# Cross-attention kernel with hand-placed semaphores: ordering of the RMS sum-of-squares activations on ScalarE, and removal of a build-time print

A Trainium2 kernel in raw Bass, reviewed for correctness before it was run.

## The reference

~~~python
import numpy as np
import jax
import jax.numpy as jnp
def _softmax(x, axis=-1):
    return jax.nn.softmax(x, axis=axis)
def _gelu(x):
    return jax.nn.gelu(x, approximate=True)
def _silu(x):
    return jax.nn.silu(x)
def _sigmoid(x):
    return jax.nn.sigmoid(x)
def _layernorm(x, axis=-1, eps=1e-05):
    m = jnp.mean(x, axis=axis, keepdims=True)
    v = jnp.var(x, axis=axis, keepdims=True)
    return (x - m) / jnp.sqrt(v + eps)
def _scatter_add(tgt, idx, src, axis=0):
    return tgt.at[idx].add(src)
def _segment_sum(src, seg, n):
    return jax.ops.segment_sum(src, seg, n)
kernel_name = 'mk_xattn_seq_d1_seqx_r4_2e50fa'
def setup_inputs(seed: int=0):
    np.random.seed(seed)
    _w = jnp.asarray
    def _rec_inputs():
        import jax
        import jax.numpy as jnp
        _rk = jax.random.key(seed)
        x = -0.000125 + 0.9999 * jax.random.normal(jax.random.fold_in(_rk, 1), (8, 512, 512), jnp.float32)
        _lenS = 512 - jax.random.randint(jax.random.fold_in(_rk, 7), (8,), 0, max(1, 512 // 4) + 1, jnp.int32)
        _lenS2 = 1601 - jax.random.randint(jax.random.fold_in(_rk, 8), (8,), 0, max(1, 1601 // 4) + 1, jnp.int32)
        _ctx_1024P = jax.random.normal(jax.random.fold_in(_rk, 11), (8, 16, 256), jnp.float32)
        _ctx_1024c = jax.random.dirichlet(jax.random.fold_in(_rk, 511), 0.3 * jnp.ones((16,), jnp.float32), (8, 1601))
        _ctx_1024t = jnp.einsum('bsk,bkd->bsd', _ctx_1024c, _ctx_1024P)
        _ctx_1024t = _ctx_1024t * jax.lax.rsqrt(jnp.mean(jnp.square(_ctx_1024t)) + 1e-12) * 0.953939
        ctx_1024 = 4.13588e-05 + 0.999923 * (_ctx_1024t + 0.3 * jax.random.normal(jax.random.fold_in(_rk, 611), (8, 1601, 256), jnp.float32))
        return (x, ctx_1024)
    x, ctx_1024 = _rec_inputs()
    def _L0_xattn_setup():
        import jax, jax.numpy as jnp
        import numpy as np
        EPS = 1e-06
        def _rmsnorm(x, w):
            var = jnp.mean(jnp.square(x), axis=-1, keepdims=True)
            return x * jax.lax.rsqrt(var + EPS) * w
        key = jax.random.key(seed)
        ks = jax.random.split(key, 6)
        B, N, M = (4, 1024, 512)
        d_model, memory_dim = (512, 256)
        hidden_states = jax.random.normal(ks[0], (B, N, d_model), dtype=jnp.float32)
        memory = jax.random.normal(ks[1], (B, M, memory_dim), dtype=jnp.float32)
        W_mem = jax.random.normal(ks[2], (d_model, memory_dim), dtype=jnp.float32) / np.sqrt(memory_dim)
        W_gate = jax.random.normal(ks[3], (d_model, 2 * d_model), dtype=jnp.float32) / np.sqrt(2 * d_model)
        b_gate = jax.random.normal(ks[4], (d_model,), dtype=jnp.float32) * 0.01
        norm_w = jnp.ones((d_model,), dtype=jnp.float32)
        return {'hidden_states': hidden_states, 'memory': memory, 'W_mem': W_mem, 'W_gate': W_gate, 'b_gate': b_gate, 'norm_w': norm_w}
    _L0_xattn_all = _L0_xattn_setup()
    _L0_xattn_in = {k: v for k, v in _L0_xattn_all.items() if k in ('W_mem', 'W_gate', 'b_gate', 'norm_w')}
    del _L0_xattn_all
    return {'x': x, 'ctx_1024': ctx_1024, 'L0_xattn_W_mem': _L0_xattn_in['W_mem'], 'L0_xattn_W_gate': _L0_xattn_in['W_gate'], 'L0_xattn_b_gate': _L0_xattn_in['b_gate'], 'L0_xattn_norm_w': _L0_xattn_in['norm_w']}
def reference(x, ctx_1024, L0_xattn_W_mem, L0_xattn_W_gate, L0_xattn_b_gate, L0_xattn_norm_w):
    import jax
    import jax.numpy as jnp
    def _L0_xattn_ref(hidden_states, memory, W_mem, W_gate, b_gate, norm_w):
        import jax, jax.numpy as jnp
        import numpy as np
        EPS = 1e-06
        def _rmsnorm(x, w):
            var = jnp.mean(jnp.square(x), axis=-1, keepdims=True)
            return x * jax.lax.rsqrt(var + EPS) * w
        D = hidden_states.shape[-1]
        memory_proj = jnp.einsum('bme,de->bmd', memory, W_mem)
        scores = jnp.einsum('bnd,bmd->bnm', hidden_states, memory_proj) / jnp.sqrt(jnp.float32(D))
        attn = jax.nn.softmax(scores, axis=-1)
        memory_context = jnp.einsum('bnm,bmd->bnd', attn, memory_proj)
        gate_input = jnp.concatenate([hidden_states, memory_context], axis=-1)
        gate = jax.nn.sigmoid(jnp.einsum('bnf,df->bnd', gate_input, W_gate) + b_gate)
        fused = hidden_states + gate * memory_context
        return _rmsnorm(fused, norm_w)
    x = _L0_xattn_ref(x, ctx_1024, L0_xattn_W_mem, L0_xattn_W_gate, L0_xattn_b_gate, L0_xattn_norm_w)
    return x
_drawn_inputs = setup_inputs
def setup_inputs(seed=0):
    import zlib
    import numpy as np
    out = dict(_drawn_inputs(seed))
    spreads = {'L0_xattn_norm_w': (1.0, 0.2)}
    factors = {'L0_xattn_b_gate': 51.813}
    for name, (base, spread) in spreads.items():
        noise = np.random.default_rng([zlib.crc32(name.encode()), seed]).standard_normal(out[name].shape)
        drawn = base * np.exp(spread * noise) if base else spread * noise
        out[name] = jnp.asarray(drawn.astype(out[name].dtype))
    for name, factor in factors.items():
        out[name] = (out[name] * factor).astype(out[name].dtype)
    return out
~~~

## The kernel before

This version failed with a data race:

~~~text
RaceCondition: Single-core race (core 0)
WRITE(squares_out) without proper synchronization with prior op WRITE(squares_out) which is Activation instruction #133, but this WRITE is only synchronized with Activation instructions through #131.
Prior Instruction I-1999 : ACT Activation wait:S[fused_done]>=R[Activation_tmp_1946] out=[dt.float32@squares_out_set:[[512, 128], [1, 512]], dt.float32@sq_sum_set+2:[[4, 128], [1, 1]]] in=[dt.float32@fused_set+1024:[[2048, 128], [1, 512]], 0, 1, 0] func=ActivationFunctionType.Square  update:S[squares_done]++1
Current Instruction I-2009 : ACT Activation wait:S[fused_done]>=R[Activation_tmp_1959] out=[dt.float32@squares_out_set:[[512, 128], [1, 512]], dt.float32@sq_sum_set+3:[[4, 128], [1, 1]]] in=[dt.float32@fused_set+1536:[[2048, 128], [1, 512]], 0, 1, 0] func=ActivationFunctionType.Square  update:S[squares_done]++1
~~~

~~~python
from contextlib import ExitStack
import concourse.bass as bass
from concourse import mybir
ALU = mybir.AluOpType
ACT = mybir.ActivationFunctionType
AX = mybir.AxisListType
F32 = mybir.dt.float32
F32R = mybir.dt.float32r
I32 = mybir.dt.int32
P = 128
EPS = 1e-6
RSQRT_MAGIC = float(0x5F3759DF)
NEWTON_STEPS = 3
def xattn_kernel(nc: bass.Bass, x, mem, w, wg, b_gate, norm_w, out):
    B, N, D = x.shape
    _, M, C = mem.shape
    NT = N // P
    DT = D // P
    CT = C // P
    MT = -(-M // P)
    LAST = M - (MT - 1) * P
    MP = -(-MT // 2)
    TMP_RING = 4
    LO_RING = 6
    assert N == 512 and D == 512 and C == 256 and MT % 2 == 1
    def rows(t):
        return P if t < MT - 1 else LAST
    with ExitStack() as ctx:
        def sb(name, shape, dt=F32):
            return ctx.enter_context(nc.sbuf_tensor(name, shape, dt))
        def sem(name):
            return ctx.enter_context(nc.semaphore(name))
        s_offset = -(-nc.sbuf_base // 32) * 32
        s = sb("s", [P, MT, N])
        p_hi = nc.alloc_sbuf_tensor_at("p_hi", [P, MT, N], F32R, offset=s_offset)
        p_tmp = sb("p_tmp", [P, TMP_RING, N])
        p_lo = sb("p_lo", [P, LO_RING, N], F32R)
        mem_raw = sb("mem_raw", [P, MT, C])
        mem_hi = sb("mem_hi", [P, MT, C], F32R)
        mem_lo = sb("mem_lo", [P, MT, C], F32R)
        mt_hi = sb("mt_hi", [P, 2, CT, 2 * P], F32R)
        mt_lo = sb("mt_lo", [P, 2, CT, 2 * P], F32R)
        x_raw = sb("x_raw", [P, NT, D])
        xt_hi = sb("xt_hi", [P, DT, N], F32R)
        xt_lo = sb("xt_lo", [P, DT, N], F32R)
        q_hi = sb("q_hi", [P, CT, N], F32R)
        q_lo = sb("q_lo", [P, CT, N], F32R)
        u_hi = sb("u_hi", [P, CT, N], F32R)
        u_lo = sb("u_lo", [P, CT, N], F32R)
        gate = sb("gate", [P, NT, D])
        fused = sb("fused", [P, NT, D])
        squares_out = sb("squares_out", [P, D])
        x_again = sb("x_again", [P, 2, D])
        w_hi = sb("w_hi", [P, DT, C], F32R)
        w_lo = sb("w_lo", [P, DT, C], F32R)
        wt_hi = sb("wt_hi", [P, CT, D], F32R)
        wt_lo = sb("wt_lo", [P, CT, D], F32R)
        wg1t_hi = sb("wg1t_hi", [P, DT, D], F32R)
        wg1t_lo = sb("wg1t_lo", [P, DT, D], F32R)
        v_hi = sb("v_hi", [P, CT, D], F32R)
        v_lo = sb("v_lo", [P, CT, D], F32R)
        bias_rows = sb("bias_rows", [P, D])
        norm_rows = sb("norm_rows", [P, D])
        run = sb("run", [P, N])
        max_rows = sb("max_rows", [P, N])
        psum_rows = sb("psum_rows", [P, N])
        diag = sb("diag", [P, NT, P])
        ident = sb("ident", [P, P])
        ones = sb("ones", [P, P])
        col_max = sb("col_max", [P, NT])
        r_sum = sb("r_sum", [P, NT])
        r_half = sb("r_half", [P, NT])
        sq_sum = sb("sq_sum", [P, NT])
        mean_sq = sb("mean_sq", [P, NT])
        r_rms = sb("r_rms", [P, NT])
        nw_a = sb("nw_a", [P, NT])
        nw_b = sb("nw_b", [P, NT])
        w_raw = x_again[:, :, :].rearrange("p a (k c) -> p (a k) c", c=C)
        wg_raw = [
            (gate, fused)[i // 2][:, 2 * (i % 2) : 2 * (i % 2) + 2, :].rearrange("p a f -> p (a f)")
            for i in range(DT)
        ]
        bank = [ctx.enter_context(nc.psum_tensor(f"bank{i}", [P, 512], F32)) for i in range(8)]
        U_BANK, S_BANK, G_BANK, CTX_BANK = 0, 2, 4, 6
        def s_bank(t):
            return bank[S_BANK + t % 3]
        def mt_bank(p):
            return bank[5 + p % 2]
        in_x, in_w, in_wg, in_rows = sem("in_x"), sem("in_w"), sem("in_wg"), sem("in_rows")
        in_mem = [sem(f"in_mem{p}") for p in range(MP)]
        in_x_again = [sem(f"in_x_again{i}") for i in range(2)]
        stored = [sem(f"stored{j}") for j in range(NT)]
        cleared, ready_ident, ready_ones, ready_pad = (
            sem("cleared"), sem("ready_ident"), sem("ready_ones"), sem("ready_pad"))
        w_split_hi, w_split_lo = sem("w_split_hi"), sem("w_split_lo")
        pe_wt, wt_split_hi, wt_split_lo = sem("pe_wt"), sem("wt_split_hi"), sem("wt_split_lo")
        pe_mt, pe_s, pe_max_t, pe_max_rows = sem("pe_mt"), sem("pe_s"), sem("pe_max_t"), sem("pe_max_rows")
        pe_sum, pe_ctx, pe_g, pe_gx = sem("pe_sum"), sem("pe_ctx"), sem("pe_g"), sem("pe_gx")
        pe_xt, pe_q, pe_u = sem("pe_xt"), sem("pe_q"), sem("pe_u")
        s_copied, mt_has_hi, mem_has_hi = sem("s_copied"), sem("mt_has_hi"), sem("mem_has_hi")
        exp_done, p_has_hi, xt_has_hi = sem("exp_done"), sem("p_has_hi"), sem("xt_has_hi")
        q_has_hi, u_has_hi, max_copied = sem("q_has_hi"), sem("u_has_hi"), sem("max_copied")
        ctx_copied, tanh_done, squares_done = sem("ctx_copied"), sem("tanh_done"), sem("squares_done")
        run_done, mt_has_lo, mem_has_lo = sem("run_done"), sem("mt_has_lo"), sem("mem_has_lo")
        col_max_done, diag_done, shifted = sem("col_max_done"), sem("diag_done"), sem("shifted")
        p_has_lo, xt_has_lo, q_has_lo = sem("p_has_lo"), sem("xt_has_lo"), sem("q_has_lo")
        u_has_lo, gx_done, r_first, r_done = sem("u_has_lo"), sem("gx_done"), sem("r_first"), sem("r_done")
        z_done, gated, fused_done = sem("z_done"), sem("gated"), sem("fused_done")
        newton, out_done = sem("newton"), sem("out_done")
        p_added = sem("p_added")
        NEWTON_OPS = 2 + 3 * NEWTON_STEPS
        WG1T, WG2T, V, WT = range(0, 4), range(4, 8), range(8, 10), range(10, 12)
        X_AT = [6, 7, 9, 11]
        def weight_bank(g):
            return bank[4 + g % 4]
        print("SBUFLEFT", nc.sbuf_bytes_remaining)
        block = ctx.enter_context(nc.Block())
        @block.sync
        def _(sp):
            def load_x(b):
                sp.dma_start(x_raw[:, :, :], x[b].rearrange("(t p) d -> p t d", p=P)).then_inc(in_x, 16)
            def load_mem(b, p):
                if p < MP - 1:
                    src = mem[b, 2 * p * P : (2 * p + 2) * P, :].rearrange("(t p) c -> p t c", p=P)
                    sp.dma_start(mem_raw[:, 2 * p : 2 * p + 2, :], src).then_inc(in_mem[p], 16)
                else:
                    sp.dma_start(mem_raw[0:LAST, MT - 1, :], mem[b, (MT - 1) * P : M, :]).then_inc(in_mem[p], 16)
            def load_x_again(b, j):
                sp.dma_start(x_again[:, j % 2, :], x[b, j * P : (j + 1) * P, :]).then_inc(in_x_again[j % 2], 16)
            def store(b, j):
                sp.wait_ge(out_done, NT * b + j + 1)
                sp.dma_start(out[b, j * P : (j + 1) * P, :], fused[:, j, :]).then_inc(stored[j], 16)
            def finish_io(b):
                for j in range(2, NT):
                    sp.wait_ge(fused_done, NT * b + j - 1)
                    load_x_again(b, j)
                for j in range(NT):
                    store(b, j)
            def iteration(b, first, last):
                if not last:
                    sp.wait_ge(pe_xt, DT * (b + 1))
                    if first:
                        sp.wait_ge(pe_wt, V[-1] + 1)
                    load_x(b + 1)
                if not first:
                    sp.wait_ge(fused_done, NT * (b - 1))
                    load_x_again(b - 1, 0)
                    load_x_again(b - 1, 1)
                if not last:
                    for p in range(MP):
                        sp.wait_ge(pe_mt, MP * b + p + 1)
                        sp.wait_ge(mem_has_lo, MP * b + p + 1)
                        load_mem(b + 1, p)
                if not first:
                    finish_io(b - 1)
            load_x(0)
            sp.dma_start(w_raw, w.rearrange("(k p) c -> p k c", p=P)).then_inc(in_w, 16)
            load_mem(0, 0)
            load_mem(0, 1)
            load_mem(0, 2)
            for i in range(DT):
                sp.dma_start(wg_raw[i], wg[i * P : (i + 1) * P, :]).then_inc(in_wg, 16)
            sp.wait_ge(ready_pad, 1)
            for p in range(3, MP):
                load_mem(0, p)
            sp.dma_start(bias_rows[:, :], b_gate.partition_broadcast(P)).then_inc(in_rows, 16)
            sp.dma_start(norm_rows[:, :], norm_w.partition_broadcast(P)).then_inc(in_rows, 16)
            for p in range(MP):
                sp.wait_ge(pe_mt, p + 1)
                sp.wait_ge(mem_has_lo, p + 1)
                load_mem(1, p)
            sp.wait_ge(pe_wt, V[-1] + 1)
            load_x(1)
            with sp.Fori(1, B - 1) as b:
                iteration(b, False, False)
            iteration(B - 1, False, True)
            sp.wait_ge(fused_done, NT * (B - 1))
            load_x_again(B - 1, 0)
            load_x_again(B - 1, 1)
            finish_io(B - 1)
            for j in range(NT):
                sp.wait_ge(stored[j], 16 * B)
        @block.tensor
        def _(pe):
            def product(dst, terms):
                n = len(terms)
                for i, (a_hi, a_lo, b_hi, b_lo) in enumerate(terms):
                    nc.tensor.matmul(dst, a_hi, b_hi, start=(i == 0), stop=False)
                    nc.tensor.matmul(dst, a_hi, b_lo, start=False, stop=False)
                    last = nc.tensor.matmul(dst, a_lo, b_hi, start=False, stop=(i == n - 1))
                return last
            def transpose_x(b, k):
                if k >= 2:
                    pe.wait_ge(xt_has_lo, DT * b + k - 1)
                for j in range(NT):
                    last = nc.tensor.transpose(
                        bank[CTX_BANK + k % 2][:, j * P : (j + 1) * P], x_raw[:, j, k * P : (k + 1) * P], ident[:, :])
                last.then_inc(pe_xt, 1)
            def query(b, c):
                product(bank[S_BANK + c][:, :], [
                    (w_hi[:, k, c * P : (c + 1) * P], w_lo[:, k, c * P : (c + 1) * P], xt_hi[:, k, :], xt_lo[:, k, :])
                    for k in range(DT)]).then_inc(pe_q, 1)
            def transpose_mem(b, p):
                pe.wait_ge(in_mem[p], 16 * (b + 1))
                if p >= 2:
                    pe.wait_ge(mt_has_lo, MP * b + p - 1)
                for c in range(CT):
                    for t in range(2 * p, min(2 * p + 2, MT)):
                        at = c * 2 * P + (t % 2) * P
                        last = nc.tensor.transpose(
                            mt_bank(p)[:, at : at + P], mem_raw[:, t, c * P : (c + 1) * P], ident[:, :])
                last.then_inc(pe_mt, 1)
            def score(b, t):
                p, m = t // 2, (t % 2) * P
                pe.wait_ge(mt_has_lo, MP * b + p + 1)
                if t >= 3:
                    pe.wait_ge(s_copied, MT * b + t - 2)
                r = rows(t)
                product(s_bank(t)[0:r, :], [
                    (mt_hi[:, p % 2, c, m : m + r], mt_lo[:, p % 2, c, m : m + r], q_hi[:, c, :], q_lo[:, c, :])
                    for c in range(CT)]).then_inc(pe_s, 1)
            def scores(b):
                pe.wait_ge(q_has_lo, CT * (b + 1))
                for p in range(MP):
                    for t in range(2 * p, min(2 * p + 2, MT)):
                        score(b, t)
                    if p + 2 < MP:
                        transpose_mem(b, p + 2)
            def transpose_max(b):
                pe.wait_ge(run_done, (MT - 1) * (b + 1))
                pe.wait_ge(s_copied, MT * (b + 1))
                for j in range(NT):
                    last = nc.tensor.transpose(
                        bank[S_BANK][:, j * P : (j + 1) * P], run[:, j * P : (j + 1) * P], ident[:, :])
                last.then_inc(pe_max_t, 1)
            def spread_max(b, first):
                pe.wait_ge(diag_done, b + 1)
                if not first:
                    pe.wait_ge(r_done, b)
                nc.tensor.matmul(bank[S_BANK + 1][:, :], ones[:, :], diag[:, :, :].rearrange("p a n -> p (a n)"),
                                 start=True, stop=True).then_inc(pe_max_rows, 1)
            def row_sums(b, behind_scores):
                pe.wait_ge(p_added, (MT - 1) * (b + 1))
                if behind_scores:
                    pe.wait_ge(s_copied, MT * (b + 1) + MT - 2)
                else:
                    pe.wait_ge(gx_done, NT * (b + 1))
                for j in range(NT):
                    last = nc.tensor.matmul(bank[S_BANK + 1][:, j : j + 1], psum_rows[:, j * P : (j + 1) * P],
                                            ones[:, 0:1], start=True, stop=True)
                last.then_inc(pe_sum, 1)
            def context(b, j, behind_scores):
                if j == 0:
                    pe.wait_ge(u_has_lo, CT * (b + 1))
                    if behind_scores:
                        pe.wait_ge(mt_has_lo, MP * (b + 2))
                        pe.wait_ge(s_copied, MT * (b + 1) + MT - 1)
                if j >= 2:
                    pe.wait_ge(ctx_copied, NT * b + j - 1)
                n = slice(j * P, (j + 1) * P)
                product(bank[CTX_BANK + j % 2][:, :], [
                    (u_hi[:, c, n], u_lo[:, c, n], wt_hi[:, c, :], wt_lo[:, c, :]) for c in range(CT)
                ]).then_inc(pe_ctx, 1)
                if j >= 2:
                    pe.wait_ge(z_done, NT * b + j - 1)
                product(bank[G_BANK + j % 2][:, :], [
                    (u_hi[:, c, n], u_lo[:, c, n], v_hi[:, c, :], v_lo[:, c, :]) for c in range(CT)
                ]).then_inc(pe_g, 1)
            def gate_x(b, j):
                if j == 0:
                    pe.wait_ge(col_max_done, b + 1)
                elif j == 1:
                    pe.wait_ge(max_copied, b + 1)
                else:
                    pe.wait_ge(gx_done, NT * b + j - 1)
                n = slice(j * P, (j + 1) * P)
                product(bank[S_BANK + j % 2][:, :], [
                    (xt_hi[:, k, n], xt_lo[:, k, n], wg1t_hi[:, k, :], wg1t_lo[:, k, :]) for k in range(DT)
                ]).then_inc(pe_gx, 1)
            def weighted(b, t):
                pe.wait_ge(p_has_lo, MT * b + t + 1)
                r = rows(t)
                for c in range(CT):
                    cs = slice(c * P, (c + 1) * P)
                    dst = bank[U_BANK + c][:, :]
                    nc.tensor.matmul(dst, mem_hi[0:r, t, cs], p_hi[0:r, t, :], start=(t == 0), stop=False)
                    nc.tensor.matmul(dst, mem_hi[0:r, t, cs], p_lo[0:r, t % LO_RING, :], start=False, stop=False)
                    last = nc.tensor.matmul(dst, mem_lo[0:r, t, cs], p_hi[0:r, t, :], start=False, stop=(t == MT - 1))
                last.then_inc(pe_u, 1)
            def weights(g):
                if g >= 8:
                    pe.wait_ge(wt_split_hi, g - 3)
                elif g >= 4:
                    pe.wait_ge(wt_split_lo, g - 3)
                dst = weight_bank(g)
                if g in V:
                    pe.wait_ge(wt_split_hi, WG2T[-1] + 1)
                    c = g - V[0]
                    for k in range(DT):
                        last = nc.tensor.matmul(dst[:, :], w_raw[:, k, c * P : (c + 1) * P], x_raw[:, k, :],
                                                start=(k == 0), stop=(k == DT - 1))
                else:
                    for i in range(DT):
                        if g in WT:
                            src = w_raw[:, i, (g - WT[0]) * P : (g - WT[0] + 1) * P]
                        else:
                            src = wg_raw[i][:, g * P : (g + 1) * P]
                        last = nc.tensor.transpose(dst[:, i * P : (i + 1) * P], src, ident[:, :])
                last.then_inc(pe_wt, 1)
            def iteration(b, first, last):
                scores(b)
                if first:
                    pe.wait_ge(in_wg, 16 * DT)
                    pe.wait_ge(mt_has_lo, MP)
                    pe.wait_ge(s_copied, MT - 1)
                    for g in WG1T:
                        weights(g)
                    transpose_max(b)
                    for g in WG2T:
                        weights(g)
                    weights(V[0])
                    spread_max(b, first)
                    for g in [V[1], *WT]:
                        weights(g)
                    pe.wait_ge(wt_split_lo, len(WG1T))
                else:
                    row_sums(b - 1, True)
                    context(b - 1, 0, True)
                    transpose_max(b)
                    context(b - 1, 1, True)
                    spread_max(b, first)
                    context(b - 1, 2, True)
                    context(b - 1, 3, True)
                for j in range(NT):
                    gate_x(b, j)
                if not last:
                    pe.wait_ge(in_x, 16 * (b + 2))
                    if first:
                        pe.wait_ge(wt_split_lo, 8)
                    else:
                        pe.wait_ge(ctx_copied, NT * b)
                    transpose_x(b + 1, 0)
                    transpose_x(b + 1, 1)
                if not first:
                    pe.wait_ge(u_has_lo, CT * b)
                pe.wait_ge(mem_has_lo, MP * (b + 1))
                for t in range(MT):
                    weighted(b, t)
                    if t in (3, 6) and not last:
                        transpose_x(b + 1, 1 + t // 3)
                    if t == 9 and not last:
                        pe.wait_ge(xt_has_lo, DT * (b + 2))
                        pe.wait_ge(gx_done, NT * (b + 1))
                        for c in range(CT):
                            query(b + 1, c)
                        if not first:
                            pe.wait_ge(z_done, NT * b)
                        transpose_mem(b + 1, 0)
                        transpose_mem(b + 1, 1)
            pe.wait_ge(ready_ident, 1)
            pe.wait_ge(ready_ones, 1)
            pe.wait_ge(ready_pad, 1)
            pe.wait_ge(in_x, 16)
            for k in range(DT):
                transpose_x(0, k)
            pe.wait_ge(w_split_lo, 1)
            pe.wait_ge(xt_has_lo, DT)
            for c in range(CT):
                query(0, c)
            transpose_mem(0, 0)
            transpose_mem(0, 1)
            iteration(0, True, False)
            with pe.Fori(1, B - 1) as b:
                iteration(b, False, False)
            iteration(B - 1, False, True)
            row_sums(B - 1, False)
            for j in range(NT):
                context(B - 1, j, False)
        @block.scalar
        def _(act):
            def copy(dst, src):
                return nc.scalar.activation(dst, src, ACT.Copy)
            def mt_hi_part(b, p):
                act.wait_ge(pe_mt, MP * b + p + 1)
                if p >= 2:
                    act.wait_ge(pe_s, MT * b + 2 * p - 2)
                elif not (isinstance(b, int) and b == 0):
                    act.wait_ge(pe_s, MT * b)
                n = 2 * P if p < MP - 1 else P
                copy(mt_hi[:, p % 2, :, 0:n], mt_bank(p)[:, :].rearrange("p (c m) -> p c m", c=CT)[:, :, 0:n]
                     ).then_inc(mt_has_hi, 1)
            def mem_hi_part(b, p, first):
                if p == 0 and not first:
                    act.wait_ge(pe_u, MT * b)
                act.wait_ge(in_mem[p], 16 * (b + 1))
                ts = slice(2 * p, min(2 * p + 2, MT))
                copy(mem_hi[:, ts, :], mem_raw[:, ts, :]).then_inc(mem_has_hi, 1)
            def copy_s(b, t):
                act.wait_ge(pe_s, MT * b + t + 1)
                copy(s[0 : rows(t), t, :], s_bank(t)[0 : rows(t), :]).then_inc(s_copied, 1)
            def exp(b, t, first):
                act.wait_ge(shifted, MT * b + t + 1)
                if t >= TMP_RING:
                    act.wait_ge(p_has_lo, MT * b + t - TMP_RING + 1)
                    act.wait_ge(p_added, (MT - 1) * b + max(t - TMP_RING, 1))
                elif not first:
                    act.wait_ge(p_has_lo, MT * b)
                    act.wait_ge(p_added, (MT - 1) * b)
                r = rows(t)
                nc.scalar.activation(p_tmp[0:r, t % TMP_RING, :], s[0:r, t, :], ACT.Exp,
                                     scale=float(D) ** -0.5).then_inc(exp_done, 1)
            def p_hi_part(b, t):
                act.wait_ge(exp_done, MT * b + t + 1)
                r = rows(t)
                copy(p_hi[0:r, t, :], p_tmp[0:r, t % TMP_RING, :]).then_inc(p_has_hi, 1)
            def softmax(b, t, first):
                if t < MT:
                    exp(b, t, first)
                if t >= 1:
                    p_hi_part(b, t - 1)
            def copy_max(b):
                act.wait_ge(pe_max_rows, b + 1)
                if not (isinstance(b, int) and b == 0):
                    act.wait_ge(shifted, MT * b)
                copy(max_rows[:, :], bank[S_BANK + 1][:, :]).then_inc(max_copied, 1)
            def copy_ctx(b, j):
                act.wait_ge(pe_ctx, NT * b + j + 1)
                if j == 0:
                    act.wait_ge(r_done, b + 1)
                if not (isinstance(b, int) and b == 0):
                    act.wait_ge(stored[j], 16 * b)
                nc.scalar.activation(fused[:, j, :], bank[CTX_BANK + j % 2][:, :], ACT.Copy,
                                     scale=r_half[:, j : j + 1]).then_inc(ctx_copied, 1)
            def tanh(b, j):
                act.wait_ge(z_done, NT * b + j + 1)
                nc.scalar.activation(gate[:, j, :], gate[:, j, :], ACT.Tanh, scale=0.5).then_inc(tanh_done, 1)
            def squares(b, j):
                act.wait_ge(fused_done, NT * b + j + 1)
                nc.scalar.activation(squares_out[:, :], fused[:, j, :], ACT.Square,
                                     accum_out=sq_sum[:, j : j + 1]).then_inc(squares_done, 1)
            def xt_hi_part(b, k, first):
                act.wait_ge(pe_xt, DT * b + k + 1)
                if k == 0 and not first:
                    act.wait_ge(pe_gx, NT * b)
                copy(xt_hi[:, k, :], bank[CTX_BANK + k % 2][:, :]).then_inc(xt_has_hi, 1)
            def q_hi_part(b, c):
                act.wait_ge(pe_q, CT * b + c + 1)
                copy(q_hi[:, c, :], bank[S_BANK + c][:, :]).then_inc(q_has_hi, 1)
            def u_hi_part(b, c):
                act.wait_ge(pe_u, MT * (b + 1))
                copy(u_hi[:, c, :], bank[U_BANK + c][:, :]).then_inc(u_has_hi, 1)
            def weights(g):
                act.wait_ge(pe_wt, g + 1)
                if g in WG1T:
                    dst = wg1t_hi[:, g - WG1T[0], :]
                elif g in WG2T:
                    dst = x_raw[:, g - WG2T[0], :]
                elif g in WT:
                    dst = wt_hi[:, g - WT[0], :]
                else:
                    dst = v_hi[:, g - V[0], :]
                copy(dst, weight_bank(g)[:, :]).then_inc(wt_split_hi, 1)
            def iteration(b, first, last):
                for p in range(MP):
                    for t in range(2 * p, min(2 * p + 2, MT)):
                        copy_s(b, t)
                    if p + 2 < MP:
                        mt_hi_part(b, p + 2)
                    mem_hi_part(b, p, first)
                if first:
                    for g in [*WG1T, *WG2T]:
                        weights(g)
                    copy_max(b)
                    for t in range(MT + 1):
                        softmax(b, t, first)
                        if t < 4:
                            weights(V[0] + t)
                        if not last and t - 1 in X_AT:
                            xt_hi_part(b + 1, X_AT.index(t - 1), False)
                        if not last and t == 12:
                            q_hi_part(b + 1, 0)
                            q_hi_part(b + 1, 1)
                else:
                    copy_ctx(b - 1, 0)
                    tanh(b - 1, 0)
                    copy_ctx(b - 1, 1)
                    copy_max(b)
                    tanh(b - 1, 1)
                    for t in range(MT + 1):
                        softmax(b, t, first)
                        if t == 1:
                            copy_ctx(b - 1, 2)
                        if t == 2:
                            tanh(b - 1, 2)
                            copy_ctx(b - 1, 3)
                        if t == 3:
                            tanh(b - 1, 3)
                        if t in (2, 4, 6, 7):
                            squares(b - 1, (2, 4, 6, 7).index(t))
                        if not last and t - 1 in X_AT:
                            xt_hi_part(b + 1, X_AT.index(t - 1), False)
                        if not last and t == 13:
                            q_hi_part(b + 1, 0)
                            q_hi_part(b + 1, 1)
                if not last:
                    mt_hi_part(b + 1, 0)
                    mt_hi_part(b + 1, 1)
                for c in range(CT):
                    u_hi_part(b, c)
            act.wait_ge(in_w, 16)
            copy(w_hi[:, :, :], w_raw).then_inc(w_split_hi, 1)
            for k in range(DT):
                xt_hi_part(0, k, True)
            for c in range(CT):
                q_hi_part(0, c)
            act.wait_ge(ready_pad, 1)
            mt_hi_part(0, 0)
            mt_hi_part(0, 1)
            iteration(0, True, False)
            with act.Fori(1, B - 1) as b:
                iteration(b, False, False)
            iteration(B - 1, False, True)
            for j in range(NT):
                copy_ctx(B - 1, j)
                tanh(B - 1, j)
                if j >= 1:
                    squares(B - 1, j - 1)
            squares(B - 1, NT - 1)
        @block.vector
        def _(dve):
            def lo_part(dst, src, hi):
                return nc.vector.tensor_tensor(dst, src, hi.bitcast(F32), ALU.subtract)
            def running_max(b, t):
                dve.wait_ge(s_copied, MT * b + t + 1)
                r = rows(t)
                if t == 1:
                    a = s[0:r, 0, :]
                else:
                    a = run[0:r, :]
                    dve.wait_ge(run_done, (MT - 1) * b + t - 1)
                nc.vector.tensor_tensor(run[0:r, :], a, s[0:r, t, :], ALU.max).then_inc(run_done, 1)
            def mt_lo_part(b, p):
                dve.wait_ge(mt_has_hi, MP * b + p + 1)
                n = 2 * P if p < MP - 1 else P
                lo_part(mt_lo[:, p % 2, :, 0:n], mt_bank(p)[:, :].rearrange("p (c m) -> p c m", c=CT)[:, :, 0:n],
                        mt_hi[:, p % 2, :, 0:n]).then_inc(mt_has_lo, 1)
            def mem_lo_part(b, p):
                dve.wait_ge(mem_has_hi, MP * b + p + 1)
                ts = slice(2 * p, min(2 * p + 2, MT))
                lo_part(mem_lo[:, ts, :], mem_raw[:, ts, :], mem_hi[:, ts, :]).then_inc(mem_has_lo, 1)
            def reduce_max(b):
                dve.wait_ge(pe_max_t, b + 1)
                nc.vector.tensor_reduce(col_max[:, :], bank[S_BANK][:, :].rearrange("p (a n) -> p a n", a=NT),
                                        AX.X, ALU.max).then_inc(col_max_done, 1)
                dve.wait_ge(col_max_done, b + 1)
                nc.vector.tensor_tensor(diag[:, :, :], ident[:, :].unsqueeze(1).broadcast_to([P, NT, P]),
                                        col_max[:, :].unsqueeze(2).broadcast_to([P, NT, P]),
                                        ALU.mult).then_inc(diag_done, 1)
            def shift(b, t):
                if t == 0:
                    dve.wait_ge(max_copied, b + 1)
                r = rows(t)
                nc.vector.tensor_tensor(s[0:r, t, :], s[0:r, t, :], max_rows[0:r, :],
                                        ALU.subtract).then_inc(shifted, 1)
            def p_lo_part(b, t):
                dve.wait_ge(p_has_hi, MT * b + t + 1)
                if t >= LO_RING:
                    dve.wait_ge(pe_u, MT * b + t - LO_RING + 1)
                r = rows(t)
                lo_part(p_lo[0:r, t % LO_RING, :], p_tmp[0:r, t % TMP_RING, :], p_hi[0:r, t, :]).then_inc(p_has_lo, 1)
            def softmax(b, t):
                if t + 2 < MT:
                    shift(b, t + 2)
                p_lo_part(b, t)
            def add_bias(b, j, first):
                dve.wait_ge(pe_gx, NT * b + j + 1)
                if not first:
                    dve.wait_ge(gated, NT * (b - 1) + j + 1)
                nc.vector.tensor_tensor(gate[:, j, :], bank[S_BANK + j % 2][:, :], bias_rows[:, :],
                                        ALU.add).then_inc(gx_done, 1)
            def xt_lo_part(b, k):
                dve.wait_ge(xt_has_hi, DT * b + k + 1)
                lo_part(xt_lo[:, k, :], bank[CTX_BANK + k % 2][:, :], xt_hi[:, k, :]).then_inc(xt_has_lo, 1)
            def q_lo_part(b, c):
                dve.wait_ge(q_has_hi, CT * b + c + 1)
                lo_part(q_lo[:, c, :], bank[S_BANK + c][:, :], q_hi[:, c, :]).then_inc(q_has_lo, 1)
            def u_lo_part(b, c):
                dve.wait_ge(u_has_hi, CT * b + c + 1)
                lo_part(u_lo[:, c, :], bank[U_BANK + c][:, :], u_hi[:, c, :]).then_inc(u_has_lo, 1)
            def reciprocal(b):
                dve.wait_ge(pe_sum, b + 1)
                nc.vector.reciprocal(r_sum[:, :], bank[S_BANK + 1][:, 0:NT]).then_inc(r_first, 1)
                dve.wait_ge(r_first, b + 1)
                nc.vector.tensor_scalar(r_half[:, :], r_sum[:, :], 0.5, None, ALU.mult).then_inc(r_done, 1)
            def gate_input(b, j):
                dve.wait_ge(pe_g, NT * b + j + 1)
                nc.vector.scalar_tensor_tensor(gate[:, j, :], bank[G_BANK + j % 2][:, :], r_sum[:, j : j + 1],
                                               gate[:, j, :], ALU.mult, ALU.add).then_inc(z_done, 1)
            def gate_ctx(b, j):
                dve.wait_ge(tanh_done, NT * b + j + 1)
                dve.wait_ge(ctx_copied, NT * b + j + 1)
                nc.vector.scalar_tensor_tensor(fused[:, j, :], gate[:, j, :], 1.0, fused[:, j, :],
                                               ALU.add, ALU.mult).then_inc(gated, 1)
            def add_x(b, j):
                dve.wait_ge(gated, NT * b + j + 1)
                dve.wait_ge(in_x_again[j % 2], 16 * (2 * b + j // 2 + 1))
                nc.vector.tensor_tensor(fused[:, j, :], fused[:, j, :], x_again[:, j % 2, :],
                                        ALU.add).then_inc(fused_done, 1)
            def rms(b):
                count = [NEWTON_OPS * b]
                def link(instruction):
                    count[0] = count[0] + 1
                    instruction.then_inc(newton, 1)
                    dve.wait_ge(newton, count[0])
                dve.wait_ge(squares_done, NT * (b + 1))
                link(nc.vector.tensor_scalar(mean_sq[:, :], sq_sum[:, :], 1.0 / D, EPS, ALU.mult, ALU.add))
                link(nc.vector.tensor_scalar(r_rms[:, :].bitcast(I32), mean_sq[:, :].bitcast(I32), -0.5, RSQRT_MAGIC,
                                             ALU.mult, ALU.add))
                for _ in range(NEWTON_STEPS):
                    link(nc.vector.tensor_tensor(nw_a[:, :], r_rms[:, :], mean_sq[:, :], ALU.mult))
                    link(nc.vector.scalar_tensor_tensor(nw_b[:, :], nw_a[:, :], -0.5, r_rms[:, :], ALU.mult, ALU.mult))
                    link(nc.vector.scalar_tensor_tensor(r_rms[:, :], nw_b[:, :], 1.5, r_rms[:, :], ALU.add, ALU.mult))
            def output(b, j):
                nc.vector.scalar_tensor_tensor(fused[:, j, :], fused[:, j, :], r_rms[:, j : j + 1], norm_rows[:, :],
                                               ALU.mult, ALU.mult).then_inc(out_done, 1)
            def weights(g):
                dve.wait_ge(wt_split_hi, g + 1)
                if g in WG1T:
                    hi, lo = wg1t_hi[:, g - WG1T[0], :], wg1t_lo[:, g - WG1T[0], :]
                elif g in WT:
                    hi, lo = wt_hi[:, g - WT[0], :], wt_lo[:, g - WT[0], :]
                else:
                    hi, lo = v_hi[:, g - V[0], :], v_lo[:, g - V[0], :]
                lo_part(lo, weight_bank(g)[:, :], hi).then_inc(wt_split_lo, 1)
            def iteration(b, first, last):
                for p in range(MP):
                    for t in range(2 * p, min(2 * p + 2, MT)):
                        if t >= 1:
                            running_max(b, t)
                    if p + 2 < MP:
                        mt_lo_part(b, p + 2)
                    mem_lo_part(b, p)
                if first:
                    dve.wait_ge(in_rows, 32)
                    for g in WG1T:
                        weights(g)
                    reduce_max(b)
                    shift(b, 0)
                    shift(b, 1)
                    for t in range(MT):
                        softmax(b, t)
                        if t < 4:
                            weights(V[0] + t)
                        if 2 <= t < 2 + NT:
                            add_bias(b, t - 2, first)
                        if t in X_AT:
                            xt_lo_part(b + 1, X_AT.index(t))
                else:
                    reciprocal(b - 1)
                    gate_input(b - 1, 0)
                    reduce_max(b)
                    gate_ctx(b - 1, 0)
                    add_x(b - 1, 0)
                    gate_input(b - 1, 1)
                    shift(b, 0)
                    shift(b, 1)
                    for t in range(MT):
                        if t < 2:
                            gate_input(b - 1, t + 2)
                        if t in (0, 2, 4):
                            gate_ctx(b - 1, 1 + t // 2)
                        if 2 <= t < 2 + NT:
                            add_bias(b, t - 2, first)
                        if t in (1, 3, 5):
                            add_x(b - 1, (t + 1) // 2)
                        softmax(b, t)
                        if not last and t in X_AT:
                            xt_lo_part(b + 1, X_AT.index(t))
                        if t == 8:
                            rms(b - 1)
                    for j in range(NT):
                        output(b - 1, j)
                if not last:
                    q_lo_part(b + 1, 0)
                    q_lo_part(b + 1, 1)
                    mt_lo_part(b + 1, 0)
                    mt_lo_part(b + 1, 1)
                for c in range(CT):
                    u_lo_part(b, c)
            nc.vector.memset(ones[:, :], 1.0).then_inc(ready_ones, 1)
            nc.vector.memset(mem_raw[:, MT - 1, :], 0.0).then_inc(ready_pad, 1)
            dve.wait_ge(w_split_hi, 1)
            lo_part(w_lo[:, :, :], w_raw, w_hi[:, :, :]).then_inc(w_split_lo, 1)
            for k in range(DT):
                xt_lo_part(0, k)
            for c in range(CT):
                q_lo_part(0, c)
            mt_lo_part(0, 0)
            mt_lo_part(0, 1)
            iteration(0, True, False)
            with dve.Fori(1, B - 1) as b:
                iteration(b, False, False)
            iteration(B - 1, False, True)
            reciprocal(B - 1)
            for j in range(NT):
                gate_input(B - 1, j)
                if j >= 1:
                    gate_ctx(B - 1, j - 1)
                    add_x(B - 1, j - 1)
            gate_ctx(B - 1, NT - 1)
            add_x(B - 1, NT - 1)
            rms(B - 1)
            for j in range(NT):
                output(B - 1, j)
        @block.gpsimd
        def _(pool):
            def add_p(b, t, first):
                pool.wait_ge(exp_done, MT * b + t + 1)
                r = rows(t)
                if t == 1:
                    if not first:
                        pool.wait_ge(pe_sum, b)
                    a = p_tmp[0:r, 0, :]
                else:
                    pool.wait_ge(p_added, (MT - 1) * b + t - 1)
                    a = psum_rows[0:r, :]
                nc.gpsimd.tensor_tensor(psum_rows[0:r, :], a, p_tmp[0:r, t % TMP_RING, :], ALU.add).then_inc(p_added, 1)
            nc.gpsimd.memset(ident[:, :], 0.0).then_inc(cleared, 1)
            pool.wait_ge(cleared, 1)
            nc.gpsimd.affine_select(out=ident[:, :], in_=ident[:, :], compare_op=ALU.not_equal, fill=1.0, base=0,
                                    pattern=[[-1, P]], channel_multiplier=1).then_inc(ready_ident, 1)
            for t in range(1, MT):
                add_p(0, t, True)
            with pool.Fori(1, B) as b:
                for t in range(1, MT):
                    add_p(b, t, False)
_INS = ["x", "ctx_1024", "L0_xattn_W_mem", "L0_xattn_W_gate", "L0_xattn_b_gate", "L0_xattn_norm_w"]
_OUTS = [((8, 512, 512), "float32")]
def kernel(**inputs):
    import numpy as _np
    import concourse.bacc as _bacc
    from concourse import mybir as _mybir
    from concourse.bass_utils import run_bass_kernel_spmd as _run
    nc = _bacc.Bacc("TRN2", target_bir_lowering=False, num_devices=1, dynamic_dma_scratch_size=1024)
    arrays, args = {}, []
    for name in _INS:
        a = _np.ascontiguousarray(inputs[name])
        arrays[f"in_{name}_dram"] = a
        args.append(nc.dram_tensor(f"in_{name}_dram", a.shape, _mybir.dt.from_np(a.dtype), kind="ExternalInput").ap())
    for i, (shape, dtype) in enumerate(_OUTS):
        dt = _mybir.dt.from_np(_np.dtype(dtype))
        args.append(nc.dram_tensor(f"out_{i}_dram", shape, dt, kind="ExternalOutput").ap())
    xattn_kernel(nc, *args)
    r = _run(nc, [arrays], core_ids=[0])
    return r.results[0]["out_0_dram"]
~~~

## The change

The kernel runs eight batches of gated cross-attention with RMS normalisation. It is software-pipelined across the engines, so the gating and normalisation of batch b-1 overlap the softmax of batch b. The four `squares` activations of a batch share one discard buffer, `squares_out`, and each leaves its row sum in its own column of `sq_sum`. The change makes each activation after a batch's first wait for the previous one's completion before it overwrites the shared buffer. It also drops a leftover print.

~~~diff
--- before.py
+++ after.py
@@ -112,9 +112,8 @@
         WG1T, WG2T, V, WT = range(0, 4), range(4, 8), range(8, 10), range(10, 12)
         X_AT = [6, 7, 9, 11]
         def weight_bank(g):
             return bank[4 + g % 4]
-        print("SBUFLEFT", nc.sbuf_bytes_remaining)
         block = ctx.enter_context(nc.Block())
         @block.sync
         def _(sp):
             def load_x(b):
@@ -435,8 +434,10 @@
                 act.wait_ge(z_done, NT * b + j + 1)
                 nc.scalar.activation(gate[:, j, :], gate[:, j, :], ACT.Tanh, scale=0.5).then_inc(tanh_done, 1)
             def squares(b, j):
                 act.wait_ge(fused_done, NT * b + j + 1)
+                if j >= 1:
+                    act.wait_ge(squares_done, NT * b + j)
                 nc.scalar.activation(squares_out[:, :], fused[:, j, :], ACT.Square,
                                      accum_out=sq_sum[:, j : j + 1]).then_inc(squares_done, 1)
             def xt_hi_part(b, k, first):
                 act.wait_ge(pe_xt, DT * b + k + 1)
~~~

## The check

The check is the build for the chip, then a run in the instruction-level simulator with its race detector on. The run must end, and the outputs must be finite and agree with the reference within bounds. The ways it can end:

A. it passes
B. a data race: two accesses to the same memory (SBUF, PSUM or DRAM) that nothing orders, a PSUM bank conflict among them
C. a semaphore race: a wait that different increments can meet, or an increment or clear that is not ordered with a wait and can change what the wait sees
D. deadlock or hang: instructions wait on each other for ever, whether the build finds the cycle, the simulator stops, or the run times out
E. NaN or inf turns up in an output or on the way
F. wrong values: finite, but they differ from the reference by more than the check allows
G. a read of memory that was never written or still holds another tile's data, or an access out of bounds
H. the build refuses the kernel: no space, an operand or instruction that the hardware rules do not allow, or a check of the builder such as low-precision accumulation
I. the chip stops the program with an error

## The review, before the run

**The reported race.** ScalarE activation #133 is `squares(0, 2)` and the current one is `squares(0, 3)`, at t = 6 and t = 7 of the first loop trip. ScalarE's newest knowledge of itself was exp(6), #131, gained through `p_hi_part`. Program order on one engine therefore does not count, and only semaphores do, for these two ScalarE writes in this kernel.

**The new wait.** `act.wait_ge(squares_done, NT * b + j)` for j = 1..3 needs the increments of j earlier squares in this batch plus 4b older ones.
- Only ScalarE increments `squares_done`, once per call in program order. The value is therefore reached exactly when `squares(b, j-1)` completes.
- The awaited instruction is earlier on the same queue, so no cycle can form.
- Inside the loop the argument is b-1. `fused_done` already uses the same kind of register expression.

**j = 0, which gets no new wait.** The previous writer is `squares(b-1, 3)`.
- `rms(b-1)` on VectorE waits `squares_done >= NT * b`. `add_x(b, 0)` comes later in VectorE order and increments `fused_done`, which `squares(b, 0)` awaits.
- The same chain covers `rms` reading `sq_sum` before column 0 is rewritten.
- It holds in the tail too, since `rms(B-2)` runs inside `iteration(B-1)`.

**Code the failed run never reached.** That run stopped in trip b = 1, so later parts need their own check.
- `fused`: `output` rewrites it after `rms`, which has waited for all squares. `store` waits `out_done`. `copy_ctx(b, j)` waits `stored[j] >= 16 * b`, which is exactly b stores.
- `r_rms`, `mean_sq`, `nw_*`: 2 + 3·3 = 11 links match `NEWTON_OPS`. Each is followed by its wait. The next `rms` is ordered behind `output` through `fused_done` and `squares_done`.
- `r_sum`: `reciprocal(b)` overwrites it after `gate_input(b-1, ·)`. TensorE waits `z_done` at t == 9 before the next `row_sums`. In the last trip that wait is skipped, but `row_sums(B-1, False)` waits `gx_done >= NT * B`, and the last `add_bias` follows those reads on VectorE.
- `r_half`: VectorE learns of the `copy_ctx` reads through `ctx_copied` in `gate_ctx`.
- `x_again`: each slot is loaded twice per batch, and the wait is `16 * (2 * b + j // 2 + 1)`. Reloads follow the matching `fused_done`.
- `p_tmp`: `max(t - TMP_RING, 1)` covers slot 0, which `add_p(1)` reads. `add_p` increments 12 times per batch, equal to `MT - 1`.
- `p_lo`: slot t is rewritten after `weighted(t-6)`. Across batches the chain runs through `pe_s` and `p_has_hi`.
- `s` and `p_hi` share bytes. `p_hi_part` waits `exp_done`, and the next `copy_s` waits a `pe_s` issued after all `weighted`.

**PSUM.**
- Bank 3: `row_sums` waits for score tiles up to 10, `spread_max` waits `r_done`, and `gate_x` 1 waits `max_copied`.
- Bank 4: `context` waits for score tile 11, and the next scores follow `z_done`.
- Banks 5 and 6: `mt_has_lo`, `z_done`, `xt_has_lo` and `ctx_copied` are among the waits that separate the users.
- Tail banks 6 and 7: no explicit `ctx_copied` wait exists at j = 0 and 1. However, `u_has_lo(B-1)` follows `u_has_hi`, which follows every `copy_ctx(B-2, ·)` on ScalarE.

**Deadlock.**
- Tail ScalarE order is c0 t0 c1 t1 s0 c2 t2 s1 c3 t3 s2 s3. VectorE gives gi0 gi1 gc0 ax0 gi2 gc1 ax1 gi3 gc2 ax2 gc3 ax3. The two interleave without a cycle.
- `rms` at VectorE t = 8 follows `p_lo(8)`. That needs ScalarE past t = 7, where the last square was issued.

**Shapes and numerics.**
- The last tile has 1601 - 1536 = 65 rows. Padding rows are zeroed before they are transposed.
- Three-term hi/lo products keep the float32r error small.
- (1 + tanh(z/2)) times half the context equals sigmoid times context.
- The reciprocal square root starts from the integer trick, where fp32 rounding is harmless. Three Newton steps then refine it, and `EPS` is inside.

**Least trusted place.** The `rms` and `output` stretch, with its integer bitcast seed, and the skipped waits of the last trip. Neither had run before, though both close on paper.

Chances: A 88%, B 5%, C 1%, D 1%, E 1%, F 2%, G 1%, H 1%, I 0%.

Forecast: A.

## The result

The version passed the check.

## Why

**What the earlier run decides.** The failed version stopped on two writes of `squares_out` by ScalarE, instructions #133 and a later one. The counts place them exactly.
- ScalarE issues 9 activations before `iteration(0)`.
- `iteration(0)` itself holds 74, which brings the total to 83.
- In the first loop trip, 25 copies and 5 further activations reach 113.
- Following the `softmax` steps from there, exp(6) is #131, p_hi(5) is #132, `squares(0, 2)` is #133, and `squares(0, 3)` is #136.

**Why only that pair was reported.** ScalarE learns about itself through `act.wait_ge(exp_done, MT * b + t + 1)` in `p_hi_part`.
- The squares are issued at t = 2, 4, 6 and 7.
- Before the square at t = 4, p_hi(3) waits for exp(3), which was issued after the square at t = 2. The same holds between t = 4 and t = 6.
- Between t = 6 and t = 7, the newest such wait is p_hi(6) on exp(6), issued before the square at t = 6. This matches the report's "through #131".

**What the change orders.** `act.wait_ge(squares_done, NT * b + j)` directly names the previous square. Only `squares` increments that semaphore, once per call, so 4b + j is reached when `squares(b, j-1)` completes. The awaited instruction is earlier on the same queue, so the wait can always be met.

**The tail needs it more than the loop.** After `iteration(B - 1, False, True)` the order is c0 t0 c1 t1 s0 c2 t2 s1 c3 t3 s2 s3.
- s1 waits for `fused_done`, which descends from t1 and c1, both before s0.
- s2 likewise hangs on t2, before s1, and s3 on t3, before s2.
- By reading, none of the three pairs was ordered before the change. The failed run never got that far, so this is not run.
- A fix of the j = 3 pair alone would have left s0 to s1 and s1 to s2 open.

**The first square of a batch** needs no new wait. `squares(b-1, 3)` is awaited by `dve.wait_ge(squares_done, NT * (b + 1))` in `rms(b-1)`. `add_x(b, 0)` follows on VectorE and raises `fused_done`, which `squares(b, 0)` awaits. This also protects column 0 of `sq_sum` from being rewritten before `rms` has read it.

**Small slips that would have broken it** (not run).
- `NT * b + j + 1` would make each guarded square wait for its own increment, a hang.
- Dropping `NT * b` would leave the wait already met from the second batch on. The race between t = 6 and t = 7 would return.

**Other risky places.** `max(t - TMP_RING, 1)` makes exp(4) wait for `add_p` at t = 1, which reads slot 0. Without the `max`, that wait would already be met and slot 0 could be overwritten while it is being read. In `rms`, 2 + 3·3 = 11 links equal `NEWTON_OPS`, so the counted waits stay aligned from batch to batch.

**Numbers.** The outputs agreed with the reference within bounds, so the seed, the Newton steps and the hi/lo products were accurate enough on these inputs.

**What stays open.** No instruction reads `squares_out`, so whether the old race could ever have changed an output is not shown. A pass also does not show which individual waits are needed. The removed `print` emits no instruction.

## On a chip

The seed in `rms` puts integers far above 2^24 through VectorE arithmetic, which the Trainium skill's page "VectorE: DVE Perf Modes" describes as fp32 inside. The chip's rounding of that result back to int32, and its float32r matmul accuracy, are not run here. Speed is not shown either.

## The review in hindsight

The review was right. The deciding step was to read the reported pair as a same-engine hazard ("Program order on one engine therefore does not count, and only semaphores do"), which holds for these two ScalarE writes in this kernel. It then checked that "The value is therefore reached exactly when `squares(b, j-1)` completes", and it closed the unguarded j = 0 through `rms` and `fused_done`. It also walked the code the failed run had not reached, which is where a second fault would most likely have been hiding.

One thin spot is real. It did not work out why the earlier squares in the same trip had gone unreported, nor that all three tail pairs lacked an order before the change. It listed the tail's ScalarE order only to rule out a cycle. Reading that same list against the parents of `fused_done` would have shown that, by the rule the detector applied, guarding every j >= 1 was necessary and not merely tidy.

## What to carry to other kernels

When several instructions on one engine other than TensorE write the same scratch buffer, find for each pair the wait or explicit drain that proves the earlier one complete, even if nobody reads the buffer. The detector in the run above did not accept issue order. Neighbouring work may supply that proof for some pairs by accident, so check every place that issues the sequence, including the code after the loop, and not only the pair in the report. After a fix, trace the code beyond the point where the failed run stopped.
